# A change to a kernel

A Trainium2 kernel in Tile for eight cores. Each change is traced through the code before it is run; then its result is given, and at the end why.

## The inputs

From the reference program:

~~~python
kernel_name = 'mk_flamingo_gated_d1_seqx_r4_ce8df3'
~~~

The reference program's inputs, by name, type and shape, before any split over the cores:

~~~text
x: bfloat16 [4, 512, 512]
ctx_1024: bfloat16 [4, 512, 256]
g_xattn: bfloat16 [1]
g_ffn: bfloat16 [1]
L0_xattn_in_proj_w: bfloat16 [512, 256]
L0_xattn_conv_w: bfloat16 [512, 4]
L0_xattn_conv_b: bfloat16 [512]
L0_xattn_x_proj_w: bfloat16 [48, 512]
L0_xattn_dt_proj_w: bfloat16 [512, 16]
L0_xattn_dt_proj_b: bfloat16 [512]
L0_xattn_A_log: bfloat16 [512, 16]
L0_xattn_D: bfloat16 [512]
L0_ffn_gate_w: bfloat16 [16, 512]
L0_ffn_w13: bfloat16 [16, 704, 512]
L0_ffn_w2: bfloat16 [16, 512, 352]
L0_ffn_sw13: bfloat16 [1408, 512]
L0_ffn_sw2: bfloat16 [512, 704]
~~~

## The kernel

This version passes the check below. Lines that stand in the diff are not repeated here, as marked.

~~~python
from concourse import mybir
import concourse.bass as bass
from concourse.masks import make_identity
from concourse.replica_groups import get_cc_xor_peer_info
F32 = mybir.dt.float32
BF = mybir.dt.bfloat16
ALU = mybir.AluOpType
AF = mybir.ActivationFunctionType
B2 = ("core_a", "core_b")
NCH = 2
L = 512 // NCH
TB = L // 128
G = 4
def input_shard_spec():
    return {
        "x": (B2, None, None),
        "ctx_1024": (B2, None, None),
        "L0_xattn_dt_proj_w": ("hbm", None),
        "L0_xattn_dt_proj_b": ("hbm",),
        "L0_xattn_A_log": ("hbm", None),
        "L0_xattn_D": ("hbm",),
        "L0_ffn_w13": ("hbm", None, None),
        "L0_ffn_w2": ("hbm", None, None),
        "L0_ffn_sw2": (None, "hbm"),
    }
def kernel(tc, ins, outs):
    nc = tc.nc
    out = outs[0]
    pid = nc.partition_id()
    half = pid % 2
    own = half * 256
    oth = 256 - own
    x = ins["x"]
    ctx = ins["ctx_1024"]
    w13 = ins["L0_ffn_w13"]
    w2 = ins["L0_ffn_w2"]
    sw13 = ins["L0_ffn_sw13"]
# ... lines 38 to 206 stand in the diff
                for eb in range(2):
                    nc.tensor.matmul(yp[:, eb, :], diagD[:, eb, :], U[:, eb, cs:cs + L], start=(eb == 0), stop=False, skip_group_check=True)
# ... lines 209 to 226 stand in the diff
                            nc.tensor.matmul(yp[:, eb, :], ident[:], hc[:, j, :], start=False, stop=(n0 + j == 15 and eb == 1), skip_group_check=True)
                yg = wp.tile([128, 2, L], BF, name="yg")
                nc.vector.scalar_tensor_tensor(yg[:], yp[:], tg[:, 0:1], sz[:, :, cs:cs + L], ALU.mult, ALU.mult)
                ys = bp.tile([128, TB, 256], BF, name=f"ys{c}")
                for tb in range(TB):
                    pt = s1tile([128, 2, 128], BF)
                    for eb in range(2):
                        nc.tensor.transpose(pt[:, eb, :], yg[:, eb, 128 * tb:128 * tb + 128], ident[:])
                    nc.scalar.activation(ys[:, tb, :].rearrange("p (a b) -> p a b", a=2), pt[:], AF.Copy)
                return ys
            def pair_allgather(cc, sem, dst, src_of):
                for arm in tc.SwitchCoreId([mybir.EngineType.Pool], n=128):
                    r = arm.logical % 8
                    for dx in (0, 1):
                        pi = get_cc_xor_peer_info(arm.logical, dx, node_id_4=arm.node_id_4)
                        ms = [e for e in range(16) if pi.peer_dma_mask >> e & 1]
                        take = ms[0:8] if dx == 0 else ms[-8:]
                        mask = sum(1 << e for e in take)
# ... lines 245 to 266 stand in the diff
                    nc.scalar.activation(hT2[:, :, 128 * tb:128 * tb + 128], pt[:], AF.Copy)
# ... lines 268 to 291 stand in the diff
                        nc.tensor.matmul(pc[:], ones[:], dg[:, 4 * q:4 * q + 4, :], start=True, stop=True)
                        nc.scalar.activation(cbc[:, 4 * q:4 * q + 4, 128 * tb:128 * tb + 128], pc[:], AF.Copy)
# ... lines 294 to 340 stand in the diff
~~~

## The check

Each version is built for the chip and then run in the instruction-level simulator with its race detector on. The run must end, and the outputs must be finite and agree with the reference within bounds. A version can fail by a data race, a semaphore race, a deadlock, NaN or inf, wrong values, a read of memory that it has not written, or a refusal by the build. The simulator fills memory that was never written with NaN and refuses most reads of bytes that still belong to an earlier tile. Tile gives a tile its slot at its first write; tiles of one tag take their slots in the order in which the code first writes them, while other ready work may be reordered; a deadlock over slots is found when the kernel is built. The race detector takes semaphore waits and drains, with what follows from them, as order. Queue order serves between TensorE's matmuls and transposes, except in the row-tile case below; on another engine it does not order a compute instruction's write after an earlier compute instruction's read, whatever the distance. It also counts as data races, when nothing orders them, two engines on one PSUM bank and 32-partition quadrant, reads included; two matmuls from different row tiles of one tiling mode into one bank and quadrant; and two Pool instructions in which different Q7 cores both read or both write the same 16 partitions, the cores being counted from each operand's start partition. A wait on an engine's compute instruction covers its earlier compute instructions. Most reads of SBUF or PSUM bytes last written under another tensor's name are refused, padding included.

## Change 1, to the kernel above

~~~diff
--- before.py
+++ after.py
@@ -38,169 +38,201 @@
     sw2 = ins["L0_ffn_sw2"]
     inw = ins["L0_xattn_in_proj_w"]
     with tc.sbuf_pool(name="const", bufs=1) as cp, tc.sbuf_pool(name="work", bufs=2) as wp, tc.sbuf_pool(name="big", bufs=1) as bp, tc.tile_pool(name="dram", bufs=1, space=bass.MemoryType.DRAM) as dp:
-        hT = cp.tile([128, 2, 512], BF, name="hT")
-        nc.sync.dma_start_transpose(out=hT[:], in_=ctx[0, :, :])
-        wn = cp.tile([128, 4, 256], BF, name="wn")
-        cw = cp.tile([128, 4, 4], BF, name="cw")
-        cb = cp.tile([128, 4, 1], BF, name="cb")
-        xpn = cp.tile([48, 2, 256], BF, name="xpn")
+        pro_cm = tc.sbuf_pool(name="pro", bufs=1)
+        pro = pro_cm.__enter__()
+        cn = pro.tile([128, 4, 256], BF, name="cn")
+        nc.sync.dma_start(out=cn[:], in_=ctx[0, :, :].rearrange("(a p) d -> p a d", p=128))
+        wn = pro.tile([128, 4, 256], BF, name="wn")
+        cw = pro.tile([128, 4, 4], BF, name="cw")
+        cbr = cp.tile([1, 2, 256], BF, name="cbr")
+        xpn = pro.tile([48, 2, 256], BF, name="xpn")
         cwd = ins["L0_xattn_conv_w"]
         cbd = ins["L0_xattn_conv_b"]
         xpd = ins["L0_xattn_x_proj_w"]
-        for i, o in enumerate((own, oth)):
+        sides = (own, oth)
+        for i, o in enumerate(sides):
             nc.scalar.dma_start(out=wn[:, 2 * i:2 * i + 2, :], in_=inw[bass.ds(o, 256), :].rearrange("(a p) d -> p a d", p=128))
+        for i, o in enumerate(sides):
             nc.sync.dma_start(out=cw[:, 2 * i:2 * i + 2, :], in_=cwd[bass.ds(o, 256), :].rearrange("(a p) d -> p a d", p=128))
-            nc.sync.dma_start(out=cb[:, 2 * i:2 * i + 2, :], in_=cbd[bass.ds(o, 256)].rearrange("(a p o) -> p a o", p=128, o=1))
-            nc.scalar.dma_start(out=xpn[0:32, i, :], in_=xpd[16:48, bass.ds(o, 256)])
-            nc.scalar.dma_start(out=xpn[32:48, i, :], in_=xpd[0:16, bass.ds(o, 256)])
-        dtn = cp.tile([128, 2, 16], BF, name="dtn")
+            nc.scalar.dma_start(out=xpn[:, i, :], in_=xpd[:, bass.ds(o, 256)])
+        for i, o in enumerate(sides):
+            nc.sync.dma_start(out=cbr[:, i, :], in_=cbd[bass.ds(o, 256)].rearrange("(o e) -> o e", o=1))
+        dtn = pro.tile([128, 2, 16], BF, name="dtn")
         nc.scalar.dma_start(out=dtn[:], in_=ins["L0_xattn_dt_proj_w"][:, :].rearrange("(a p) r -> p a r", p=128))
         dtT = cp.tile([17, 256], BF, name="dtT")
         nc.scalar.dma_start(out=dtT[16:17, :], in_=ins["L0_xattn_dt_proj_b"][:].rearrange("(o e) -> o e", o=1))
-        Al = cp.tile([128, 2, 16], BF, name="Al")
+        Al = pro.tile([128, 2, 16], BF, name="Al")
         nc.sync.dma_start(out=Al[:], in_=ins["L0_xattn_A_log"][:, :].rearrange("(a p) r -> p a r", p=128))
-        Dv = cp.tile([128, 2, 1], BF, name="Dv")
-        nc.sync.dma_start(out=Dv[:], in_=ins["L0_xattn_D"][:].rearrange("(a p o) -> p a o", p=128, o=1))
-        gx = cp.tile([128, 2], BF, name="gx")
-        nc.sync.dma_start(out=gx[:, 0:1], in_=ins["g_xattn"][:].rearrange("(o e) -> o e", o=1).broadcast_to([128, 1]))
-        nc.sync.dma_start(out=gx[:, 1:2], in_=ins["g_ffn"][:].rearrange("(o e) -> o e", o=1).broadcast_to([128, 1]))
-        xe = cp.tile([128, 2, 512], BF, name="xe")
+        Dv = pro.tile([128, 2, 1], BF, name="Dv")
+        nc.gpsimd.dma_start(out=Dv[:], in_=ins["L0_xattn_D"][:].rearrange("(a p o) -> p a o", p=128, o=1))
+        gx = pro.tile([128, 2], BF, name="gx")
+        nc.gpsimd.dma_start(out=gx[:, 0:1], in_=ins["g_xattn"][:].rearrange("(o e) -> o e", o=1).broadcast_to([128, 1]))
+        nc.gpsimd.dma_start(out=gx[:, 1:2], in_=ins["g_ffn"][:].rearrange("(o e) -> o e", o=1).broadcast_to([128, 1]))
+        xe = pro.tile([128, 2, 512], BF, name="xe")
         nc.sync.dma_start(out=xe[:], in_=x[0, bass.ds(own, 256), :].rearrange("(a p) l -> p a l", p=128))
         xtok = cp.tile([128, 4, 512], BF, name="xtok")
-        nc.sync.dma_start(out=xtok[:], in_=x[0, :, :].rearrange("(a p) l -> p a l", p=128))
-        gn = cp.tile([16, 512], BF, name="gn")
+        gn = pro.tile([16, 512], BF, name="gn")
         gw = ins["L0_ffn_gate_w"]
-        nc.sync.dma_start(out=gn[0:8, :], in_=gw[bass.ds(half * 8, 8), :])
-        nc.sync.dma_start(out=gn[8:16, :], in_=gw[bass.ds(8 - half * 8, 8), :])
-        W13 = []
-        W2 = []
-        for e in range(9):
-            a = cp.tile([128, 4, 704], BF, name=f"w13_{e}")
-            b = cp.tile([128, 3, 512], BF, name=f"w2_{e}")
+        W13 = [cp.tile([128, 4, 704], BF, name=f"w13_{e}") for e in range(9)]
+        W2 = [cp.tile([128, 3, 512], BF, name=f"w2_{e}") for e in range(9)]
+        def load_expert(e):
             if e < 8:
-                nc.sync.dma_start_transpose(out=a[:], in_=w13[e, :, :])
+                nc.sync.dma_start_transpose(out=W13[e][:], in_=w13[e, :, :])
                 s2 = w2[e, :, :]
             else:
                 for i in range(2):
-                    nc.sync.dma_start_transpose(out=a[:, :, 352 * i:352 * i + 352], in_=sw13[bass.ds(half * 352 + 704 * i, 352), :])
+                    nc.sync.dma_start_transpose(out=W13[e][:, :, 352 * i:352 * i + 352], in_=sw13[bass.ds(half * 352 + 704 * i, 352), :])
                 s2 = sw2[:, :]
-            nc.sync.dma_start_transpose(out=b[:, 0:2, :], in_=s2[:, 0:256])
-            nc.sync.dma_start_transpose(out=b[:, 2, :], in_=s2[:, 224:352])
-            nc.gpsimd.memset(b[0:32, 2, :], 0.0)
-            W13.append(a)
-            W2.append(b)
-        identf = cp.tile([128, 128], F32, name="identf")
+            nc.sync.dma_start_transpose(out=W2[e][:, 0:2, :], in_=s2[:, 0:256])
+            nc.sync.dma_start_transpose(out=W2[e][:, 2, :], in_=s2[:, 224:352])
+        identf = pro.tile([128, 128], F32, name="identf")
         make_identity(nc, identf[:])
         ident = cp.tile([128, 128], BF, name="ident")
         nc.vector.tensor_copy(ident[:], identf[:])
-        eps = cp.tile([128, 1], F32, name="eps")
-        nc.vector.memset(eps[:], 1e-5)
         ones = cp.tile([128, 128], BF, name="ones")
         nc.vector.memset(ones[:], 1.0)
-        cbf = cp.tile([128, 4], F32, name="cbf")
-        nc.vector.tensor_copy(cbf[:], cb[:, :, 0])
-        cwf = cp.tile([128, 4, 4], F32, name="cwf")
+        onr = cp.tile([1, L], BF, name="onr")
+        nc.vector.memset(onr[:], 1.0)
+        dta = cp.tile([17, 512], BF, name="dta")
+        nc.vector.memset(dta[:], 1.0)
+        xs = cp.tile([128, 4, 515], BF, name="xs")
+        nc.vector.memset(xs[:, :, 0:3], 0.0)
+        tg = cp.tile([128, 2], F32, name="tg")
+        nc.scalar.activation(tg[:], gx[:], AF.Tanh)
+        nc.vector.tensor_scalar(tg[:], tg[:], 0.5, None, ALU.mult)
+        cwf = pro.tile([128, 4, 4], F32, name="cwf")
         nc.vector.tensor_copy(cwf[:], cw[:])
-        Dvf = cp.tile([128, 2], F32, name="Dvf")
-        nc.vector.tensor_copy(Dvf[:], Dv[:, :, 0])
         diag = cp.tile([128, 16, 128], BF, name="diag")
         for eb in range(4):
             for k in range(4):
                 nc.vector.tensor_scalar(diag[:, 4 * eb + k, :], ident[:], cwf[:, eb, k:k + 1], None, ALU.mult)
+        Dvf = pro.tile([128, 2], F32, name="Dvf")
+        nc.vector.tensor_scalar(Dvf[:], Dv[:, :, 0], 0.5, None, ALU.mult)
         diagD = cp.tile([128, 2, 128], BF, name="diagD")
         for eb in range(2):
             nc.vector.tensor_scalar(diagD[:, eb, :], ident[:], Dvf[:, eb:eb + 1], None, ALU.mult)
-        tg = cp.tile([128, 2], F32, name="tg")
-        nc.scalar.activation(tg[:], gx[:], AF.Tanh)
         An = cp.tile([128, 2, 16], F32, name="An")
         nc.scalar.activation(An[:], Al[:], AF.Exp)
         nc.vector.tensor_scalar(An[:], An[:], -1.0, None, ALU.mult)
+        hT = cp.tile([128, 2, 4, 128], BF, name="hT")
+        hTf = hT[:].rearrange("p k a b -> p k (a b)")
         WT = cp.tile([128, 2, 4, 128], BF, name="WT")
         xpT = cp.tile([128, 4, 48], BF, name="xpT")
         gT = cp.tile([128, 4, 16], BF, name="gT")
-        xs = cp.tile([128, 4, 515], BF, name="xs")
-        nc.vector.memset(xs[:, :, 0:3], 0.0)
         U = cp.tile([128, 4, 512], BF, name="U")
         sz = cp.tile([128, 2, 512], BF, name="sz")
         hlast = cp.tile([128, 2, 16], BF, name="hlast")
-        dta = cp.tile([17, 512], BF, name="dta")
-        nc.vector.memset(dta[:], 1.0)
+        dAs = cp.tile([128, 4, G, L], F32, name="dAs")
+        fa = dAs[:].rearrange("p a g l -> p (a g l)").bitcast(BF).rearrange("p (r t f) -> p r t f", r=8, t=TB)
         bcd = dp.tile([NCH, 32, L], BF, name="bcd")
-        for eb in range(2):
-            st = wp.tile([128, 6], F32, name="st")
-            nc.vector.bn_stats(st[:], xe[:, eb, :])
-            mv = wp.tile([128, 2], F32, name="mv")
-            nc.vector.bn_aggr(mv[:], st[:])
-            rs = wp.tile([128, 1], F32, name="rs")
-            nc.scalar.activation(rs[:], mv[:, 1:2], AF.Ln, bias=eps[:])
-            nc.scalar.activation(rs[:], rs[:], AF.Exp, scale=-0.5)
-            z = wp.tile([128, 512], F32, name="z")
-            nc.vector.tensor_scalar(z[:], xe[:, eb, :], mv[:, 0:1], rs[:], ALU.subtract, ALU.mult)
-            nc.scalar.activation(sz[:, eb, :], z[:], AF.Silu)
+        def rsqrt(v, n):
+            ve = wp.tile([128, n], F32, name="rq_ve")
+            nc.vector.tensor_scalar(ve[:], v, 1e-5, None, ALU.add)
+            y = wp.tile([128, n], F32, name="rq_y")
+            sh = wp.tile([128, n], mybir.dt.int32, name="rq_sh")
+            nc.vector.tensor_scalar(sh[:], ve[:].bitcast(mybir.dt.int32), 1, None, ALU.arith_shift_right)
+            nc.vector.tensor_scalar(y[:].bitcast(mybir.dt.int32), sh[:], -1.0, 1597463007.0, ALU.mult, ALU.add)
+            a = wp.tile([128, n], F32, name="rq_a")
+            for _ in range(3):
+                nc.vector.scalar_tensor_tensor(a[:], y[:], -0.5, y[:], ALU.mult, ALU.mult)
+                nc.vector.tensor_tensor(a[:], a[:], ve[:], ALU.mult)
+                nc.vector.scalar_tensor_tensor(y[:], a[:], 1.5, y[:], ALU.add, ALU.mult)
+            return y
+        def layernorm_stats(src2, n):
+            mv = wp.tile([128, n, 2], F32, name="mv")
+            for i in range(n):
+                st = wp.tile([128, 6], F32, name="st")
+                nc.vector.bn_stats(st[:], src2[i])
+                nc.vector.bn_aggr(mv[:, i, :], st[:])
+            return mv, rsqrt(mv[:, :, 1], n)
+        delta = {}
+        du = {}
+        BC = {}
+        def stage1_pre(c, pool, bufs, bcq):
+            cs = c * L
+            def ptile(shape, dt):
+                return pool.tile(shape, dt, name="s1", tag="s1", bufs=bufs)
+            for eb in range(4):
+                p1 = ptile([128, L], F32)
+                for k in range(2):
+                    nc.tensor.matmul(p1[:], WT[:, k, eb, :], hTf[:, k, cs:cs + L], start=(k == 0), stop=(k == 1))
+                nc.scalar.activation(xs[:, eb, 3 + cs:3 + cs + L], p1[:], AF.Copy)
+                p2 = ptile([128, L], F32)
+                nc.tensor.matmul(p2[:], cbr[:, eb // 2, 128 * (eb % 2):128 * (eb % 2) + 128], onr[:], start=True, stop=False)
+                for k in range(4):
+                    nc.tensor.matmul(p2[:], diag[:, 4 * eb + k, :], xs[:, eb, cs + k:cs + k + L], start=False, stop=(k == 3))
+                th = wp.tile([128, L], F32, name="th")
+                nc.scalar.activation(th[:], p2[:], AF.Tanh, scale=0.5)
+                nc.vector.scalar_tensor_tensor(U[:, eb, cs:cs + L], th[:], 1.0, p2[:], ALU.add, ALU.mult)
+            p3 = ptile([32, L], F32)
+            for eb in range(4):
+                nc.tensor.matmul(p3[:], xpT[:, eb, 16:48], U[:, eb, cs:cs + L], start=(eb == 0), stop=(eb == 3))
+            bc = wp.tile([32, L], BF, name="bc")
+            nc.scalar.activation(bc[:], p3[:], AF.Copy)
+            bcq.dma_start(out=bcd[c, :, :], in_=bc[:])
+            BC[c] = []
+            for g in range(16 // G):
+                BCt = bp.tile([128, 2, G, L], BF, name="BC", bufs=5)
+                for s_ in range(2):
+                    bcq.dma_start(out=BCt[:, s_, :, :], in_=bcd[c, 16 * s_ + g * G:16 * s_ + g * G + G, :].rearrange("(o n) l -> o n l", o=1).broadcast_to([128, G, L]))
+                BC[c].append(BCt)
+            p4 = ptile([16, L], F32)
+            for eb in range(4):
+                nc.tensor.matmul(p4[:], xpT[:, eb, 0:16], U[:, eb, cs:cs + L], start=(eb == 0), stop=(eb == 3))
+            nc.scalar.activation(dta[0:16, cs:cs + L], p4[:], AF.Copy)
+            p5 = ptile([128, 2, L], F32)
+            for eb in range(2):
+                nc.tensor.matmul(p5[:, eb, :], dtT[:, 128 * eb:128 * eb + 128], dta[:, cs:cs + L], start=True, stop=True)
+            t = wp.tile([128, 2, L], F32, name="sp", bufs=1)
+            nc.scalar.activation(t[:], p5[:], AF.Abs)
+            nc.scalar.activation(t[:], t[:], AF.Exp, scale=-1.0)
+            nc.scalar.activation(t[:], t[:], AF.Ln, bias=1.0)
+            d = wp.tile([128, 2, L], F32, name="delta")
+            nc.vector.scalar_tensor_tensor(d[:], p5[:], 0.0, t[:], ALU.max, ALU.add)
+            u_ = wp.tile([128, 2, L], BF, name="du")
+            nc.vector.scalar_tensor_tensor(u_[:], d[:], 0.5, U[:, 0:2, cs:cs + L], ALU.mult, ALU.mult)
+            delta[c] = d
+            du[c] = u_
         with tc.psum_pool(name="pa", bufs=3) as pa:
+            for k in range(2):
+                t = pa.tile([128, 4, 128], BF, name="pt")
+                for lb in range(4):
+                    nc.tensor.transpose(t[:, lb, :], cn[:, lb, 128 * k:128 * k + 128], ident[:])
+                nc.vector.tensor_copy(hT[:, k, :, :], t[:])
             for k in range(2):
                 t = pa.tile([128, 4, 128], BF, name="pt")
                 for eb in range(4):
                     nc.tensor.transpose(t[:, eb, :], wn[:, eb, 128 * k:128 * k + 128], ident[:])
-                nc.vector.tensor_copy(WT[:, k, :, :], t[:])
+                nc.scalar.activation(WT[:, k, :, :], t[:], AF.Copy)
             t = pa.tile([128, 4, 48], BF, name="pt")
             for k in range(4):
                 nc.tensor.transpose(t[:, k, :], xpn[:, k // 2, 128 * (k % 2):128 * (k % 2) + 128], ident[0:48, 0:48])
-            nc.vector.tensor_copy(xpT[:], t[:])
+            nc.scalar.activation(xpT[:], t[:], AF.Copy, scale=0.5)
             t = pa.tile([16, 2, 128], BF, name="pt")
             for k in range(2):
                 nc.tensor.transpose(t[:, k, :], dtn[:, k, :], ident[:])
-            nc.vector.tensor_copy(dtT[0:16, :].rearrange("p (a b) -> p a b", a=2), t[:])
+            nc.scalar.activation(dtT[0:16, :].rearrange("p (a b) -> p a b", a=2), t[:], AF.Copy)
+            stage1_pre(0, pa, 4, nc.gpsimd)
+            for e in (0, 1, 2, 3, 4, 8):
+                load_expert(e)
+            mv, rs = layernorm_stats([xe[:, 0, :], xe[:, 1, :]], 2)
+            for eb in range(2):
+                z = pro.tile([128, 512], F32, name="z", bufs=2)
+                nc.vector.tensor_scalar(z[:], xe[:, eb, :], mv[:, eb, 0:1], rs[:, eb:eb + 1], ALU.subtract, ALU.mult)
+                th = pro.tile([128, 512], F32, name="thz", bufs=2)
+                nc.scalar.activation(th[:], z[:], AF.Tanh, scale=0.5)
+                nc.vector.scalar_tensor_tensor(sz[:, eb, :], th[:], 1.0, z[:], ALU.add, ALU.mult)
+            nc.gpsimd.dma_start(out=xtok[:], in_=x[0, :, :].rearrange("(a p) l -> p a l", p=128))
+            nc.gpsimd.dma_start(out=gn[0:8, :], in_=gw[bass.ds(half * 8, 8), :])
+            nc.gpsimd.dma_start(out=gn[8:16, :], in_=gw[bass.ds(8 - half * 8, 8), :])
             t = pa.tile([128, 4, 16], BF, name="pt")
             for k in range(4):
                 nc.tensor.transpose(t[:, k, :], gn[:, 128 * k:128 * k + 128], ident[0:16, 0:16])
-            nc.vector.tensor_copy(gT[:], t[:])
-        with tc.psum_pool(name="pb", bufs=1) as pb:
+            nc.scalar.activation(gT[:], t[:], AF.Copy)
+        pro_cm.__exit__(None, None, None)
+        with tc.psum_pool(name="pb", bufs=1) as pb, tc.sbuf_pool(name="moew", bufs=2) as mp, tc.sbuf_pool(name="moeb", bufs=1) as mb:
             def s1tile(shape, dt):
                 return pb.tile(shape, dt, name="s1", tag="s1", bufs=1)
-            delta = {}
-            du = {}
-            BC = {}
-            def stage1_pre(c):
-                cs = c * L
-                for eb in range(4):
-                    p1 = s1tile([128, L], F32)
-                    for k in range(2):
-                        nc.tensor.matmul(p1[:], WT[:, k, eb, :], hT[:, k, cs:cs + L], start=(k == 0), stop=(k == 1))
-                    nc.scalar.activation(xs[:, eb, 3 + cs:3 + cs + L], p1[:], AF.Copy)
-                    p2 = s1tile([128, L], F32)
-                    for k in range(4):
-                        nc.tensor.matmul(p2[:], diag[:, 4 * eb + k, :], xs[:, eb, cs + k:cs + k + L], start=(k == 0), stop=(k == 3))
-                    nc.scalar.activation(U[:, eb, cs:cs + L], p2[:], AF.Silu, bias=cbf[:, eb:eb + 1])
-                p3 = s1tile([32, L], F32)
-                for eb in range(4):
-                    nc.tensor.matmul(p3[:], xpT[:, eb, 0:32], U[:, eb, cs:cs + L], start=(eb == 0), stop=(eb == 3))
-                bc = wp.tile([32, L], BF, name="bc")
-                nc.scalar.activation(bc[:], p3[:], AF.Copy)
-                nc.scalar.dma_start(out=bcd[c, :, :], in_=bc[:])
-                BC[c] = []
-                for g in range(16 // G):
-                    BCt = bp.tile([128, 2, G, L], BF, name="BC", bufs=5)
-                    for s_ in range(2):
-                        nc.scalar.dma_start(out=BCt[:, s_, :, :], in_=bcd[c, 16 * s_ + g * G:16 * s_ + g * G + G, :].rearrange("(o n) l -> o n l", o=1).broadcast_to([128, G, L]))
-                    BC[c].append(BCt)
-                p4 = s1tile([16, L], F32)
-                for eb in range(4):
-                    nc.tensor.matmul(p4[:], xpT[:, eb, 32:48], U[:, eb, cs:cs + L], start=(eb == 0), stop=(eb == 3))
-                nc.scalar.activation(dta[0:16, cs:cs + L], p4[:], AF.Copy)
-                p5 = s1tile([128, 2, L], F32)
-                for eb in range(2):
-                    nc.tensor.matmul(p5[:, eb, :], dtT[:, 128 * eb:128 * eb + 128], dta[:, cs:cs + L], start=True, stop=True)
-                t = wp.tile([128, 2, L], F32, name="sp")
-                nc.scalar.activation(t[:], p5[:], AF.Abs)
-                nc.scalar.activation(t[:], t[:], AF.Exp, scale=-1.0)
-                nc.scalar.activation(t[:], t[:], AF.Ln, bias=1.0)
-                d = wp.tile([128, 2, L], F32, name="delta")
-                nc.vector.scalar_tensor_tensor(d[:], p5[:], 0.0, t[:], ALU.max, ALU.add)
-                u_ = wp.tile([128, 2, L], BF, name="du")
-                nc.vector.tensor_tensor(u_[:], d[:], U[:, 0:2, cs:cs + L], ALU.mult)
-                delta[c] = d
-                du[c] = u_
             def stage1_scan(c):
                 cs = c * L
                 yp = pb.tile([128, 2, L], F32, name="yp")
@@ -209,18 +241,18 @@
                 for g in range(16 // G):
                     n0 = g * G
                     for eb in range(2):
-                        dA = wp.tile([128, G, L], F32, name="dA")
+                        dA = dAs[:, (2 * g + eb) % 4, :, :]
                         for j in range(G):
                             nc.scalar.activation(dA[:, j, :], delta[c][:, eb, :], AF.Exp, scale=An[:, eb, n0 + j:n0 + j + 1])
                         db = wp.tile([128, G, L], BF, name="db")
                         nc.vector.tensor_tensor(db[:], du[c][:, eb:eb + 1, :].broadcast_to([128, G, L]), BC[c][g][:, 0, :, :], ALU.mult)
-                        h = wp.tile([128, G, L], BF, name="h")
+                        h = wp.tile([128, G, L], BF, name="h", bufs=3)
                         for j in range(G):
                             init = 0.0 if c == 0 else hlast[:, eb, n0 + j:n0 + j + 1]
                             nc.vector.tensor_tensor_scan(h[:, j, :], dA[:, j, :], db[:, j, :], init, ALU.mult, ALU.add)
                         if c + 1 < NCH:
                             nc.gpsimd.tensor_copy(hlast[:, eb, n0:n0 + G], h[:, :, L - 1])
-                        hc = wp.tile([128, G, L], BF, name="hc")
+                        hc = wp.tile([128, G, L], BF, name="hc", bufs=3)
                         eng = nc.gpsimd if g % 2 == 1 else nc.vector
                         eng.tensor_tensor(hc[:], h[:], BC[c][g][:, 1, :, :], ALU.mult)
                         for j in range(G):
@@ -245,22 +277,16 @@
                         cc.remote_dma(dst[:, r % 2], src_of((r ^ dx) % 2), remote_sem=sem, pid=pi.peer_pid, routing_id=pi.peer_routing_id, dma_engine_mask=mask)
                 cc.wait_inc(sem, 16, acquire=[dst[:]])
             def moe(c, yf):
-                hT2 = bp.tile([128, 4, L], BF, name="hT2")
-                cbc = bp.tile([128, 8, L], BF, name="cbc")
-                xht = bp.tile([128, TB, 512], F32, name="xh")
+                hT2 = mb.tile([128, 4, L], BF, name="hT2")
+                cbc = mb.tile([128, 8, L], BF, name="cbc")
+                x1 = mb.tile([128, TB, 512], F32, name="x1")
                 for tb in range(TB):
-                    x1 = wp.tile([128, 512], F32, name="x1")
-                    nc.vector.tensor_tensor(x1[:].rearrange("p (a b) -> p a b", a=2), yf[:, :, tb, :], xtok[:, c * TB + tb, :].rearrange("p (a b) -> p a b", a=2), ALU.add)
-                    st = wp.tile([128, 6], F32, name="st")
-                    nc.vector.bn_stats(st[:], x1[:])
-                    mv = wp.tile([128, 2], F32, name="mv")
-                    nc.vector.bn_aggr(mv[:], st[:])
-                    rs = wp.tile([128, 1], F32, name="rs")
-                    nc.scalar.activation(rs[:], mv[:, 1:2], AF.Ln, bias=eps[:])
-                    nc.scalar.activation(rs[:], rs[:], AF.Exp, scale=-0.5)
-                    hn = wp.tile([128, 512], BF, name="hn")
-                    nc.vector.tensor_scalar(hn[:], x1[:], mv[:, 0:1], rs[:], ALU.subtract, ALU.mult)
-                    nc.gpsimd.tensor_scalar(xht[:, tb, :], x1[:], 0.5, None, ALU.mult)
+                    nc.vector.tensor_tensor(x1[:, tb, :].rearrange("p (a b) -> p a b", a=2), yf[:, :, tb, :], xtok[:, c * TB + tb, :].rearrange("p (a b) -> p a b", a=2), ALU.add)
+                mv, rs = layernorm_stats([x1[:, tb, :] for tb in range(TB)], TB)
+                for tb in range(TB):
+                    hn = mp.tile([128, 512], BF, name="hn")
+                    nc.vector.tensor_scalar(hn[:], x1[:, tb, :], mv[:, tb, 0:1], rs[:, tb:tb + 1], ALU.subtract, ALU.mult)
+                    nc.gpsimd.tensor_scalar(x1[:, tb, :], x1[:, tb, :], 0.5, None, ALU.mult)
                     pt = s1tile([128, 4, 128], BF)
                     for k in range(4):
                         nc.tensor.transpose(pt[:, k, :], hn[:, 128 * k:128 * k + 128], ident[:])
@@ -268,24 +294,24 @@
                     pl = s1tile([128, 16], F32)
                     for k in range(4):
                         nc.tensor.matmul(pl[:], hT2[:, k, 128 * tb:128 * tb + 128], gT[:, k, :], start=(k == 0), stop=(k == 3))
-                    lg = wp.tile([128, 16], F32, name="lg")
+                    lg = mp.tile([128, 16], F32, name="lg")
                     nc.vector.tensor_copy(lg[:], pl[:])
-                    t8 = wp.tile([128, 8], F32, name="t8")
+                    t8 = mp.tile([128, 8], F32, name="t8")
                     nc.vector.max(t8[:], lg[:])
-                    nm = wp.tile([128, 1], F32, name="nm")
+                    nm = mp.tile([128, 1], F32, name="nm")
                     nc.vector.tensor_scalar(nm[:], t8[:, 0:1], -1.0, None, ALU.mult)
-                    ex = wp.tile([128, 16], F32, name="ex")
-                    Z = wp.tile([128, 1], F32, name="Z")
+                    ex = mp.tile([128, 16], F32, name="ex")
+                    Z = mp.tile([128, 1], F32, name="Z")
                     nc.scalar.activation(ex[:], lg[:], AF.Exp, bias=nm[:], accum_out=Z[:])
-                    me = wp.tile([128, 16], F32, name="me")
-                    S = wp.tile([128, 1], F32, name="S")
+                    me = mp.tile([128, 16], F32, name="me")
+                    S = mp.tile([128, 1], F32, name="S")
                     nc.vector.scalar_tensor_tensor(me[:], lg[:], t8[:, 5:6], ex[:], ALU.is_ge, ALU.mult, accum_out=S[:])
-                    rd = wp.tile([128, 1], F32, name="rd")
+                    rd = mp.tile([128, 1], F32, name="rd")
                     nc.vector.scalar_tensor_tensor(rd[:], Z[:], 1e-20, S[:], ALU.mult, ALU.add)
                     nc.vector.reciprocal(rd[:], rd[:])
-                    cm = wp.tile([128, 8], BF, name="cm")
+                    cm = mp.tile([128, 8], BF, name="cm")
                     nc.vector.tensor_scalar(cm[:], me[:, 0:8], rd[:], None, ALU.mult)
-                    dg = wp.tile([128, 8, 128], BF, name="dg")
+                    dg = mp.tile([128, 8, 128], BF, name="dg")
                     nc.vector.tensor_tensor(dg[:], ident[:].rearrange("p (o b) -> p o b", o=1).broadcast_to([128, 8, 128]), cm[:].rearrange("p (a o) -> p a o", o=1).broadcast_to([128, 8, 128]), ALU.mult)
                     for q in range(2):
                         pc = s1tile([128, 4, 128], F32)
@@ -294,47 +320,65 @@
                 acc = [pb.tile([128, 512], F32, name=f"acc{tb}") for tb in range(TB)]
                 order = [8] + list(range(8))
                 for idx, e in enumerate(order):
-                    act = wp.tile([128, 3, L], BF, name="act")
+                    act = mp.tile([128, 3, L], BF, name="act")
                     pg = pb.tile([128, 2, L], F32, name="pg", tag="gu", bufs=4)
                     pu = pb.tile([128, 2, L], F32, name="pu", tag="gu", bufs=4)
                     pr = pb.tile([128, 2, L], F32, name="pr", tag="gu", bufs=4)
                     for dst, i0 in ((pg[:, 0, :], 0), (pg[:, 1, :], 128), (pr[:, 0, :], 224), (pu[:, 0, :], 352), (pu[:, 1, :], 480), (pr[:, 1, :], 576)):
                         for k in range(4):
                             nc.tensor.matmul(dst, W13[e][:, k, i0:i0 + 128], hT2[:, k, :], start=(k == 0), stop=(k == 3))
-                    s = wp.tile([128, 3, L], BF, name="s")
-                    nc.scalar.activation(s[:, 0:2, :], pg[:], AF.Silu)
-                    nc.scalar.activation(s[:, 2, :], pr[:, 0, :], AF.Silu)
+                    s = mp.tile([128, 3, L], BF, name="s")
+                    th = mp.tile([128, 3, L], F32, name="tht", bufs=1)
+                    nc.scalar.activation(th[:, 0:2, :], pg[:], AF.Tanh, scale=0.5)
+                    nc.scalar.activation(th[:, 2, :], pr[:, 0, :], AF.Tanh, scale=0.5)
+                    nc.vector.scalar_tensor_tensor(s[:, 0:2, :], th[:, 0:2, :], 1.0, pg[:], ALU.add, ALU.mult)
+                    nc.vector.scalar_tensor_tensor(s[:, 2, :], th[:, 2, :], 1.0, pr[:, 0, :], ALU.add, ALU.mult)
                     if e < 8:
-                        nc.gpsimd.tensor_tensor(s[:], s[:], cbc[:, e:e + 1, :].broadcast_to([128, 3, L]), ALU.mult)
+                        nc.vector.tensor_tensor(s[:], s[:], cbc[:, e:e + 1, :].broadcast_to([128, 3, L]), ALU.mult)
                     nc.vector.tensor_tensor(act[:, 0:2, :], s[:, 0:2, :], pu[:], ALU.mult)
                     nc.vector.tensor_tensor(act[:, 2, :], s[:, 2, :], pr[:, 1, :], ALU.mult)
                     for tb in range(TB):
                         for k in range(3):
                             nc.tensor.matmul(acc[tb][:], act[:, k, 128 * tb:128 * tb + 128], W2[e][:, k, :], start=(idx == 0 and k == 0), stop=(idx == 8 and k == 2))
-                part = bp.tile([128, TB, 512], BF, name="part")
+                part = mb.tile([128, TB, 512], BF, name="part")
                 for tb in range(TB):
-                    nc.vector.scalar_tensor_tensor(part[:, tb, :], acc[tb][:], tg[:, 1:2], xht[:, tb, :], ALU.mult, ALU.add)
+                    nc.vector.scalar_tensor_tensor(part[:, tb, :], acc[tb][:], tg[:, 1:2], x1[:, tb, :], ALU.mult, ALU.add)
                 return part
             yfs = [bp.tile([128, 2, TB, 256], BF, name=f"yf{c}") for c in range(NCH)]
-            fas = [dp.tile([1024, 512], BF, name=f"fa{c}") for c in range(NCH)]
-            stage1_pre(0)
-            stage1_pre(1)
-            ys0 = stage1_scan(0)
-            pr2t = [bp.tile([128, 2, 512], BF, name=f"prr{c}") for c in range(NCH)]
-            with tc.collective(replica_groups=[list(range(8))], shared_outs=[t[:] for t in yfs + fas + pr2t], sems=6) as cc:
-                def fin2(c, part):
-                    pair_allgather(cc, cc.sems[2 + 2 * c], pr2t[c], lambda r: part[:, r, :])
-                    fin = bp.tile([128, 512], BF, name=f"fin{c}")
-                    nc.vector.tensor_tensor(fin[:], pr2t[c][:, 0, :], pr2t[c][:, 1, :], ALU.add)
-                    fa = fas[c]
-                    cc.remote_dma_broadcast_einops(fa[:], fin[:], remote_sem=cc.sems[3 + 2 * c], repeat="R p f -> S (R p) f")
-                    cc.wait_inc(cc.sems[3 + 2 * c], 16, acquire=[fa[:]])
-                    for b in range(4):
-                        nc.sync.dma_start(out=out[b, c * L:(c + 1) * L, :], in_=fa[256 * b:256 * b + 256, :])
-                pair_allgather(cc, cc.sems[0], yfs[0], lambda r: ys0[:])
+            def send_to_root(cc, sem, dst, src):
+                for arm in tc.SwitchCoreId([mybir.EngineType.Pool], n=128):
+                    r = arm.logical % 8
+                    base = arm.logical - r
+                    pi = get_cc_xor_peer_info(arm.logical, r, node_id_4=arm.node_id_4)
+                    cc.remote_dma(dst[:, r], src[:], remote_sem=sem, pid=pi.peer_pid, routing_id=pi.peer_routing_id, dma_engine_mask=pi.peer_dma_mask)
+                    if r == 0:
+                        total = sum(get_cc_xor_peer_info(base + q, q, node_id_4=arm.node_id_4).peer_dma_mask.bit_count() for q in range(8))
+                        cc.wait_inc(sem, total, acquire=[dst])
+            def store(c):
+                for b in range(4):
+                    fo = mp.tile([128, TB, 512], BF, name="fo")
+                    nc.vector.tensor_tensor(fo[:], fa[:, 2 * b], fa[:, 2 * b + 1], ALU.add)
+                    nc.sync.dma_start(out=out[b, c * L:(c + 1) * L, :].rearrange("(t p) f -> p t f", p=128), in_=fo[:])
+            with tc.manual_schedule(engines={mybir.EngineType.Pool}):
+                ys0 = stage1_scan(0)
+                stage1_pre(1, pb, 1, nc.sync)
+                for e in (0, 1, 2, 3, 4, 8):
+                    nc.gpsimd.memset(W2[e][0:32, 2, :], 0.0)
+                with tc.collective(replica_groups=[list(range(8))], shared_outs=[yfs[0][:]], sems=1, alternate_barrier_sems=True) as cc:
+                    pair_allgather(cc, cc.sems[0], yfs[0], lambda r: ys0[:])
+                for e in (5, 6, 7):
+                    load_expert(e)
                 ys1 = stage1_scan(1)
+                for e in (5, 6, 7):
+                    nc.gpsimd.memset(W2[e][0:32, 2, :], 0.0)
+                with tc.collective(replica_groups=[list(range(8))], shared_outs=[yfs[1][:]], sems=1, alternate_barrier_sems=True) as cc:
+                    pair_allgather(cc, cc.sems[0], yfs[1], lambda r: ys1[:])
+                nc.gpsimd.memset(dAs[:], 0.0)
                 part0 = moe(0, yfs[0])
-                pair_allgather(cc, cc.sems[1], yfs[1], lambda r: ys1[:])
-                fin2(0, part0)
+                with tc.collective(replica_groups=[list(range(8))], shared_outs=[fa], sems=1, alternate_barrier_sems=True) as cc:
+                    send_to_root(cc, cc.sems[0], fa, part0)
+                store(0)
                 part1 = moe(1, yfs[1])
-                fin2(1, part1)
+                with tc.collective(replica_groups=[list(range(8))], shared_outs=[fa], sems=1, alternate_barrier_sems=True) as cc:
+                    send_to_root(cc, cc.sems[0], fa, part1)
+                store(1)
~~~

### Trace

1. The hunks in order.
- Prologue: a `pro` pool is opened by hand. `cn` is a plain load of ctx, `cbr` is a bias row, and `xpn` is loaded unpermuted. `load_expert` is deferred, and the W2 memsets, on Pool before and after, move later. New tiles: `onr`, `dAs` [128,4,G,L] F32, and `fa`, a bf16 view of `dAs`.
- `rsqrt` by integer shift and Newton steps; `layernorm_stats`; `stage1_pre` with pool, bufs and queue arguments; Silu becomes tanh with halves folded elsewhere.
- Pool `pa`: transposes on tag `pt` (3 bufs) and stage 1 on tag `s1` (4 bufs). `pro` is closed, then `moew` and `moeb` open.
- Scan: `dA` is a slice of `dAs`; `h` and `hc` get 3 bufs.
- `moe`: `x1` replaces `xh`; s is multiplied on Vector.
- Tail: `send_to_root`, `store`, `manual_schedule` on Pool, four collectives.

2. PSUM in `pa`. `pt` [128,4,128] bf16 is 1 KiB, so 3 banks; `s1` takes 4, the largest being [128,2,256] F32 = 2 KiB. That is 7 of 8. In `pb`: s1 1, yp 1, gu 4, acc0 and acc1 2, so 8. Both fit.

3. Halves. U now holds (tanh(p2/2)+1)·p2 = 2·silu. `xpT` is scaled 0.5, `Dvf` is 0.5·D, and du = d·0.5·U, so B, C, dt, D and du come out as before. `sz` is twice silu; `tg` is halved in both columns. yg uses `tg[:, 0:1]`, half of tanh, against doubled sz. In `moe`, s is doubled and `tg[:, 1:2]` halved. These all cancel.

4. x_proj order. Earlier rows 16:48 went to 0:32 and rows 0:16 to 32:48. Now the rows keep source order, and `xpT[:, eb, 16:48]` feeds p3 while `0:16` feeds p4. The same rows are selected.

5. Conv bias. `cbr[:, eb // 2, 128 * (eb % 2):…]` is [1,128] and `onr[:]` is [1,L], so K=1 and the output is 128 by L. `start=True` opens the group and the four taps follow with start=False. cbr[0, i, e] is the bias of side i, and eb 0,1 are side 0. This matches the diag order.

6. `rsqrt`. Is the integer arithmetic exact enough? sh is v>>1 in int32; -1·sh + 1597463007 in fp32 rounds to multiples of 64 near 1.07e9. The guess moves by a relative 1e-5, and three Newton steps repair it. Step: a = -0.5y², a·ve, (a+1.5)·y. This is correct. The [128,2] tiles share tag sizes across calls, n = 2 = TB. `y` is returned and read soon after; bufs is 2 and Tile adds the waits. The `mv[:, i, :]` output is [128,2].

7. An arithmetic shift on an int32 view: the Trainium skill says bit-vector mode carries raw bits for logical shifts, and it names arithmetic shifts among the ALU operations. An immediate of 1 with an int32 view in and out gives bits>>1 for positive ve.

8. Does the `pro` exit leave live names? `gn`, `xe`, `cn`, `wn`, `Al`, `gx` and `cwf` are all read before the exit; `z` and `thz` too. `identf` is read once. Later `mp` and `mb` tiles reuse the bytes after releases that Tile tracks. `th` in wp is [128,L]. Nothing later reads a `pro` tile.

9. SBUF total, per partition. cp: W13 9·5632 = 50688; W2 9·3072 = 27648; dAs 4·4·256·4 = 16384; hT 2048; xtok 4096; diag 4096; diagD 512; xs 4120; U 4096; sz 2048; WT 2048; dta 1024; dtT 512; cbr 1024; onr 512; ident and ones 512; xpT, gT, An and hlast about 750. About 122100.
wp: th 2·1024, bc 2·512, sp 2048, delta 2·2048, du 2·1024, db 2·2048, h 3·2048, hc 3·2048, yg 2·1024, small tiles about 0.5 KiB; about 30 KiB = 30300.
bp: BC 5·4096 = 20480; ys0 and ys1 1024 each; yf0 and yf1 2048 each; 26624.
mp: hn 2·1024, dg 2·2048, act 2·1536, s 2·1536, tht 3072, fo 2·2048 (TB·512·2 = 2048), small about 0.5 KiB; about 17408 + 600 = 19.9 KiB at most when summed 2048+4096+3072+3072+3072+4096 = 19456.
mb: hT2 2048, cbc 4096, x1 4096, part 2048; 12288.
Sum: 122100 + 30300 + 26624 + 20000 + 12288 = about 211300 against about 208 KiB. This lies within 5 KiB, so bytes are needed.

10. In bytes. cp: 50688+27648 = 78336; +16384 = 94720; +hT 2048, xtok 4096, diag 4096, diagD 512 = 105472; xs 4·515·2 = 4120 gives 109592; U 4096, sz 2048, WT 2048 = 117784; dta 1024, dtT 512, cbr 1024, onr 512 = 120856; ident 256, ones 256 = 121368; xpT 384, gT 128, An 128, hlast 64, tg 8 = 122080; rounding of a few tiles to 32 bytes adds 48: 122128.
wp: 2048+1024+2048+4096+2048+4096+6144+6144+2048 = 29696; mv, st, rq_ve, rq_y, rq_sh, rq_a at 32 each by 2 = 384; 30080.
bp 26624. mp: 19456 + lg, ex, me 64 each by 2 = 384, and t8, nm, Z, S, rd, cm at 32 by 2 = 384; 20224. mb 12288.
Total 211344, leaving about 1,500 under about 212,800. Before the exit, `pro` (cn 2048, wn 2048, xpn 1024, xe 2048, gn 1024, identf 512, z and thz 8192, small about 400) is 17.3 KB, below mp + mb. Space fits, narrowly.

11. W2 memset. The transpose fills `W2[e][:, 2, :]` with columns 224:352, then Pool zeroes rows 0:32, which repeat 224:256. The memsets follow each `load_expert` in program order, and both groups precede `moe(0, …)`, so experts 0–4, 8 and 5–7 are all covered. `[0:32]` starts at partition 0.

12. `fa` aliasing. `fa` is [128, 8, TB, 512] bf16: 8·2·512·2 = 16384 bytes, equal to `dAs`. Remote peers write into `fa` while a slower core might still run scan 1. `nc.gpsimd.memset(dAs[:], 0.0)` comes after `stage1_scan(1)`, and writes every byte under the name dAs on Pool after the Exp writes and scan reads. The collective lists `shared_outs=[fa]`, so its entry barrier waits for local accesses of `fa` before any peer sends. The memset also gives the non-root cores, which receive nothing, zeros, finite as bf16, for `store`.

13. `send_to_root`: in each group of eight, r sends to peer r xor r = 0, at slot `dst[:, r]`. Core 0 sends to itself with dx = 0, a case `pair_allgather` also uses. Does the wait total match? Only r == 0 waits, for the sum of the bit counts of the masks. By contrast `pair_allgather` waits 16 for two masks of 8 engines, so one increment comes per engine in the mask. The total follows that rule. Non-root cores have no wait; their `store` reads `fa` with nothing arriving, and writes their own `out`.

14. Does every core have to produce the output? Earlier each core received a broadcast and wrote all of `out`. Now only core 0 has right data; cores 1–7 would write zeros for chunk 0. Does `out` belong to one core or to each? `input_shard_spec` gives no output entry and its lines are unchanged. The name `send_to_root`, with the deliberate memset to make cores 1–7 finite, presumes that only core 0's output counts. No printed line settles it.

15. Slot meaning. Cores 2b and 2b+1 hold half 0 and 1 of batch b; `store` adds `fa[:, 2 * b]` and `fa[:, 2 * b + 1]`, laid out p, t, f, and writes rows t·128+p of the chunk. `part[:, tb, :]` is token 128·tb+p. This is consistent, and x1·0.5 is added by both halves.

16. Second use of `fa`. Chunk 1's sends must not land before `store(0)` on core 0 has read. The entry of the fourth collective with `shared_outs=[fa]` depends on those Vector reads, and remote cores send only past its barrier. `alternate_barrier_sems=True` separates successive barriers. Does `part` get overwritten by `moe(1)` while a send still reads it? Non-root cores wait on no arrival; the send's source read must be tracked by the collective's exit or local completion, as Tile does for a DMA source.

17. Slot order. `stage1_pre(1)` now follows scan 0 in code; BC has 5 bufs, of which chunk 0 holds 4, and chunk 1 needs 3 released by scan 0. These precede it, so there is no cycle. On the manually scheduled Pool, `hlast` copies and odd-g `hc` products come in code order before the memsets and collective 1. Memsets wait on sync transposes that depend on no Pool work. The chunk 0 BC loads are on Pool's queue, before this block.

18. PSUM pairs: p2 is read by Scalar then by Vector, and pg likewise; Tile serialises a same-bank pair. GpSimd touches only SBUF: `x1` scaled in place is one instruction with equal start partitions, ordered after Vector's `hn` read.

19. Weighing: the riskiest new access is the remote write into `fa` over `dAs`, closed by the Pool memset and the collective's `shared_outs=[fa]`. The space margin is thin but positive. The open point is whether cores 1–7 must hold the output; no line shows that they must. The forecast is a pass, with wrong values as the remaining fear.

Verdict before the run: it passes the check (chance of passing: 66 in 100).

### Result

The version passed the check.

## Why change 1 passed

A near version produced NaN or inf:

~~~text
concourse.bass_interp.WorkerFailure: Worker process crashed during simulation: 5 (exit code 1), 6 (exit code 1)
Worker 5 raised bass_rust.NonfiniteError: dAs_214 has 9943 nan elements, 7.585906982421875%
(The other workers' errors are in this exception's `raised`, and on stderr.)
~~~

From that version to this one:

~~~diff
--- before.py
+++ after.py
@@ -372,11 +372,13 @@
                 for e in (5, 6, 7):
                     nc.gpsimd.memset(W2[e][0:32, 2, :], 0.0)
-                with tc.collective(replica_groups=[list(range(8))], shared_outs=[yfs[1][:], fa], sems=2, alternate_barrier_sems=True) as cc:
-                    part0 = moe(0, yfs[0])
+                with tc.collective(replica_groups=[list(range(8))], shared_outs=[yfs[1][:]], sems=1, alternate_barrier_sems=True) as cc:
                     pair_allgather(cc, cc.sems[0], yfs[1], lambda r: ys1[:])
-                    send_to_root(cc, cc.sems[1], fa, part0)
+                nc.gpsimd.memset(dAs[:], 0.0)
+                part0 = moe(0, yfs[0])
+                with tc.collective(replica_groups=[list(range(8))], shared_outs=[fa], sems=1, alternate_barrier_sems=True) as cc:
+                    send_to_root(cc, cc.sems[0], fa, part0)
                 store(0)
+                part1 = moe(1, yfs[1])
                 with tc.collective(replica_groups=[list(range(8))], shared_outs=[fa], sems=1, alternate_barrier_sems=True) as cc:
-                    part1 = moe(1, yfs[1])
                     send_to_root(cc, cc.sems[0], fa, part1)
                 store(1)
~~~

The weak point is `fa`, a bf16 view of the F32 tile `dAs`. By the code, every core's arm in `send_to_root` targets peer r xor r = 0, so only core 0 receives parts. Yet `store` runs on all cores and reads `fa[:, 2 * b]` and `fa[:, 2 * b + 1]`. On cores 1 to 7 those bytes are whatever stood in `dAs`. `nc.gpsimd.memset(dAs[:], 0.0)`, placed after `stage1_scan(1)` and before the sends, makes them zero; core 0's eight slots are overwritten by the sends.

The near version lacks that memset. Its message lists workers 5 and 6, neither of which is a root, and names `dAs_214` on worker 5. 9943 elements at 7.585906982421875% means 131072 = 128 × 2 × 512, the shape of one `fa[:, r]` slot. A whole F32 `dA` slice also has 131072 elements, but the Exp writes and the scan reads take 128 × 256 = 32768 each. So the failing read is one of the adds in `store(0)`, likely the first: F32 exponentials, finite as F32, read as bf16, where a low half may encode NaN. The message does not name the instruction. The rule comes from the code and the message: every core must hold finite bf16 in `fa` before `store`. The near diff also moves `moe` out of the collectives; nothing ties that to the NaN.

On a chip. No chip run of this version is shown, and a pass in the simulator leaves that open.

The trace in hindsight. The forecast was right; steps 12 to 14 decided it, with the memset keeping non-root cores finite.
False steps. 9: "17408 + 600 = 19.9 KiB"; the list sums to 19456, as step 10 uses. 10: "adds 48"; 32-byte rounding adds 8 for `xs` and 24 for `tg`, so 32, a total of 211328 and about 1,500 spare. 13: "Non-root cores have no wait"; the join pads their arms to the largest count, and `store` follows it. 17: "depend on no Pool work"; Tile serializes transposes against remote sends, so experts 5 to 7 follow the first collective's Pool sends, without a cycle.
Steps 12 and 16 assumed the collective's barrier and source tracking. The pass settles that only core 0's output need be right (14), the space, and the wait total.

To carry over. When a receive buffer is a view of a tile of another dtype and only one core is sent data, check what the other cores' bytes decode to before they read it.
